# A change to a kernel

A Trainium2 kernel in Tile for eight cores. Each change is traced through the code before it is run; then its result is given, and at the end why.

## The inputs

From the reference program:

~~~python
kernel_name = 'mk_xattn_seq_d2_seqx_r8_6285d1'
~~~

The reference program's inputs, by name, type and shape, before any split over the cores:

~~~text
x: bfloat16 [4, 256, 512]
ctx_4096: bfloat16 [4, 1601, 512]
fside_BxSxS_0: bfloat16 [4, 256, 256]
~~~

## The kernel

This version passes the check below.

~~~python
from contextlib import ExitStack
from concourse import bass, mybir
from concourse.libnrt import get_dma_mask_from_physical, PhysicalAddress, logical_to_physical_core_id
from concourse.masks import make_identity
F32 = mybir.dt.float32
BF16 = mybir.dt.bfloat16
ACT = mybir.ActivationFunctionType
OP = mybir.AluOpType
POOL = mybir.EngineType.Pool
SP = mybir.EngineType.SP
ACTE = mybir.EngineType.Activation
BIG = -(2.0**100)
NODE = 128
def input_shard_spec():
    b = (("core_a", "core_b"), None, None)
    return {"x": b, "ctx_4096": b}
def _target(arm, rank):
    lg = arm.logical
    dst = lg - lg % 8 + rank
    phys = logical_to_physical_core_id(dst % NODE, arm.node_id_4 & 1, trn_type="TRN2")
    pa = PhysicalAddress.from_phys(phys)
    assert phys // 8 == arm.pa.phys // 8
    return pa, get_dma_mask_from_physical(arm.pa.phys, phys)
def _mask_from(arm, src, dst):
    lg = arm.logical - arm.logical % 8
    phys = [
        logical_to_physical_core_id((lg + r) % NODE, arm.node_id_4 & 1, trn_type="TRN2") for r in (src, dst)
    ]
    return get_dma_mask_from_physical(*phys)
def _arms(tc, *engines):
    for arm in tc.SwitchCoreId(list(engines), n=2 * NODE):
        yield arm, arm.logical % 8
def kernel(tc, ins, outs):
    nc = tc.nc
    x, ctx, w = ins["x"], ins["ctx_4096"], ins["fside_BxSxS_0"]
    out = outs[0]
    with (
        tc.sbuf_pool(name="const", bufs=1) as const,
        tc.sbuf_pool(name="work", bufs=2) as work,
        tc.psum_pool(name="ps", bufs=1) as ps,
        ExitStack() as stack,
    ):
        c_sb = const.tile([128, 12, 512], BF16, name="c_sb")
        c_tail = const.tile([128, 512], BF16, name="c_tail")
        x_sb = const.tile([128, 2, 256], BF16, name="x_sb")
        w_sb = const.tile([128, 4, 2, 256], BF16, name="w_sb")
        at_own = [const.tile([128, 4, 128], BF16, name=f"at_own{t}") for t in range(2)]
        zt = [[const.tile([128, 256], BF16, name=f"zt{b}_{t}") for t in range(2)] for b in range(8)]
        zp = [[const.tile([128, 256], BF16, name=f"zp{b}_{t}") for t in range(2)] for b in range(8)]
        s_own = const.tile([128, 2, 256], BF16, name="s_own")
        s_peer = const.tile([128, 2, 256], BF16, name="s_peer")
        mine = const.tile([128, 2, 256], BF16, name="mine")
        gat = [const.tile([128, 2, 256], BF16, name=f"gat{b}") for b in range(8)]
        cuts = [(0, 1), (1, 3), (3, 6), (6, 9), None, (9, 11), (11, 12)]
        main = ctx[0, 0:1536, :].rearrange("(p k) m -> p k m", k=12)
        for cut in cuts:
            if cut is None:
                nc.sync.dma_start(out=c_tail[0:65, :], in_=ctx[0, 1536:1601, :])
            else:
                nc.sync.dma_start(out=c_sb[:, cut[0] : cut[1], :], in_=main[:, cut[0] : cut[1], :])
        h_sp = nc.sync.partition_id() % 2
        xr = x[0].rearrange("(c p) n -> p c n", p=128)
        nc.sync.dma_start(out=x_sb[:], in_=xr[:, :, bass.ds(h_sp * 256, 256)])
        nc.sync.dma_start(out=w_sb[:], in_=w.rearrange("b (o p) i -> p b o i", p=128))
        h_pe = nc.tensor.partition_id() % 2
        h_act = nc.scalar.partition_id() % 2
        junk = const.tile([128, 512], BF16, name="junk")
        neg_half = const.tile([128, 128], BF16, name="neg_half")
        ident_f = const.tile([128, 128], F32, name="ident_f")
        ident = const.tile([128, 128], BF16, name="ident")
        big_i = const.tile([128, 128], BF16, name="big_i")
        nc.vector.memset(junk[:], 0.0)
        nc.vector.memset(neg_half[:], -0.5)
        make_identity(nc, ident_f[:])
        cc = stack.enter_context(
            tc.collective(
                replica_groups=[list(range(8))],
                shared_outs=[t[:] for z in zp for t in z] + [s_peer[:]] + [t[:] for t in gat],
                sems=25,
            )
        )
        z_sems, f_sems, s_sem = cc.sems[0:16], cc.sems[16:24], cc.sems[24]
        def send_pair(moves):
            for arm, rank in _arms(tc, POOL):
                pa, mask = _target(arm, rank ^ 1)
                for dst, src, sem in moves:
                    cc.remote_dma(
                        dst, src, remote_sem=sem, pid=pa.pnc, routing_id=pa.rid, dma_engine_mask=mask
                    )
            for dst, src, sem in moves:
                cc.wait_inc(sem, 16, acquire=[dst])
        banks = [f"bank{i}" for i in range(8)]
        def psum(i, shape, dt=F32):
            return ps.tile(shape, dt, name=f"ps{i}", tag=banks[i])
        stack.enter_context(
            tc.manual_schedule(
                engines={mybir.EngineType.PE, mybir.EngineType.DVE, mybir.EngineType.Activation}
            )
        )
        nc.vector.tensor_copy(ident[:], ident_f[:])
        nc.vector.tensor_scalar(out=big_i[:], in0=ident_f[:], scalar1=BIG, scalar2=None, op0=OP.mult)
        warm = psum(7, [128, 512])
        for _ in range(5):
            nc.tensor.matmul(warm[:], junk[:, 0:128], junk[:], start=True, stop=True)
        g = [psum(t, [128, 512]) for t in range(2)]
        sq = const.tile([128, 13, 256], F32, name="sq")
        nc.vector.memset(sq[:, 12, :], 0.0)
        def gram(k, first=False):
            c = c_sb[:, k, :] if k < 12 else c_tail[0:65, :]
            for t in range(2):
                nc.tensor.matmul(
                    g[t][:], c[:, bass.ds(h_pe * 256 + t * 128, 128)], c,
                    start=first, stop=False, skip_group_check=True,
                )
        def add(o, a, b):
            nc.vector.tensor_tensor(sq[:, o, :], sq[:, a, :], sq[:, b, :], op=OP.add)
        for cut in cuts:
            if cut is None:
                nc.scalar.square(sq[0:65, 12, :], c_tail[0:65, bass.ds(h_act * 256, 256)])
                gram(12)
            else:
                nc.scalar.square(sq[:, cut[0] : cut[1], :], c_sb[:, cut[0] : cut[1], bass.ds(h_act * 256, 256)])
                for k in range(*cut):
                    gram(k, first=(k == 0))
        add(0, 0, 1)
        add(0, 0, 2)
        add(0, 0, 3)
        add(0, 0, 4)
        add(0, 0, 5)
        add(6, 6, 7)
        add(0, 0, 8)
        add(0, 0, 6)
        add(0, 0, 12)
        add(0, 0, 9)
        add(0, 0, 10)
        add(0, 0, 11)
        nc.vector.tensor_copy(s_own[:, 0, :], sq[:, 0, :])
        nc.vector.tensor_tensor(s_own[:, 1, :], sq[:, 0, :], s_own[:, 0, :], op=OP.subtract)
        send_pair([(s_peer[:], s_own[:], s_sem)])
        for s, off in ((s_own, h_pe * 256), (s_peer, 256 - h_pe * 256)):
            for t in range(2):
                for q in range(2):
                    nc.tensor.matmul(
                        g[t][:, bass.ds(off, 256)], neg_half[:], s[:, q, :], start=False,
                        stop=(s is s_peer and q == 1), skip_group_check=True,
                    )
        wt = const.tile([128, 4, 2, 256], BF16, name="wt")
        def turn_w(b):
            tp = psum(6 + b % 2, [128, 2, 256], BF16)
            for i in range(2):
                for o in range(2):
                    nc.tensor.transpose(
                        tp[:, i, o * 128 : (o + 1) * 128], w_sb[:, b, o, i * 128 : (i + 1) * 128], ident[:]
                    )
            nc.scalar.copy(wt[:, b, :, :], tp[:])
        def lrelu(dst, src):
            nc.vector.scalar_tensor_tensor(out=dst, in0=src, scalar=0.01, in1=src, op0=OP.mult, op1=OP.max)
        pf = const.tile([128, 2, 128], BF16, name="pf")
        pq = const.tile([128, 2, 128], BF16, name="pq")
        for t, p in ((0, pf), (1, pq)):
            lrelu(p[:], x_sb[:, :, t * 128 : (t + 1) * 128])
        turn_w(0)
        pts = [psum(2 + t, [128, 2, 128]) for t in range(2)]
        for t in range(2):
            for o in range(2):
                nc.tensor.matmul(
                    pts[t][:, o, :], ident[:], x_sb[:, o, t * 128 : (t + 1) * 128],
                    start=(o == 0), stop=True, skip_group_check=True,
                )
        def adjacency():
            m8 = [work.tile([128, 8], F32, name="m8") for _ in range(2)]
            r = [work.tile([128, 512], BF16, name="r") for _ in range(2)]
            for t in range(2):
                nc.vector.max(out=m8[t][:], in_=g[t][:])
            for t in range(2):
                nc.vector.match_replace(
                    out=r[t][:], in_to_replace=m8[t][:], in_values=g[t][:], imm_value=BIG
                )
            for t in range(2):
                tp = psum(t, [128, 4, 128])
                for j in range(4):
                    off = (h_pe * 256 + j * 128) if j < 2 else (256 - h_pe * 256 + (j - 2) * 128)
                    nc.tensor.matmul(
                        tp[:, j, :], r[t][:, bass.ds(off, 128)], ident[:], start=(j == 0), stop=(j != t),
                        skip_group_check=True,
                    )
                    if j == t:
                        nc.tensor.matmul(
                            tp[:, j, :], ident[:], big_i[:], start=False, stop=True, skip_group_check=True
                        )
                nc.scalar.activation(at_own[t][:], tp[:], ACT.Relu, scale=1.0 / BIG)
        for blk in range(8):
            b = blk % 4
            zf = psum(4, [128, 256])
            zs = psum(5, [128, 256])
            if blk == 0:
                for z, p in ((zf, pf), (zs, pq)):
                    for i in range(2):
                        nc.tensor.matmul(z[:], p[:, i, :], wt[:, b, i, :], start=(i == 0), stop=(i == 1))
            else:
                xf = work.tile([128, 2, 128], BF16, name="xf")
                xs = work.tile([128, 128], BF16, name="xs")
                pos = work.tile([128, 128], BF16, name="pos")
                lin = work.tile([128, 128], BF16, name="lin")
                pf = work.tile([128, 2, 128], BF16, name="pfw")
                pq = work.tile([128, 128], BF16, name="pqw")
                nc.scalar.copy(xf[:], pts[0][:])
                nc.vector.tensor_scalar(
                    out=pos[:], in0=pts[1][:, 0, :], scalar1=0.99, scalar2=0.0, op0=OP.mult, op1=OP.max
                )
                nc.scalar.mul(lin[:], pts[1][:, 0, :], 0.01)
                lrelu(pf[:], xf[:])
                nc.scalar.copy(xs[:], pts[1][:, 1, :])
                lrelu(pq[:], xs[:])
                nc.tensor.matmul(zs[:], pos[:], wt[:, b, 0, :], start=True, stop=False)
                nc.tensor.matmul(zs[:], lin[:], wt[:, b, 0, :], start=False, stop=False)
                for i in range(2):
                    nc.tensor.matmul(zf[:], pf[:, i, :], wt[:, b, i, :], start=(i == 0), stop=(i == 1))
                nc.tensor.matmul(zs[:], pq[:], wt[:, b, 1, :], start=False, stop=True)
            (nc.scalar.mul if blk == 0 else nc.vector.tensor_scalar_mul)(zt[blk][0][:], zf[:], 1.0 / 9.0)
            nc.scalar.mul(zt[blk][1][:], zs[:], 1.0 / 9.0)
            send_pair([(zp[blk][t][:], zt[blk][t][:], z_sems[2 * blk + t]) for t in range(2)])
            if blk == 0:
                for q in range(1, 4):
                    turn_w(q)
                adjacency()
            zall = zt[blk] + zp[blk]
            if blk == 0:
                order = [(j, t) for t in range(2) for j in range(4)]
            else:
                order = [(0, 0), (0, 1), (1, 0), (1, 1), (2, 0), (3, 0), (2, 1), (3, 1)]
            for j, t in order:
                for o in range(2):
                    nc.tensor.matmul(
                        pts[t][:, o, :], zall[j][:, o * 128 : (o + 1) * 128], at_own[t][:, j, :],
                        start=False, stop=(j == 3), skip_group_check=True,
                    )
        nc.scalar.copy(mine[:, :, 0:128], pts[0][:])
        nc.vector.tensor_copy(mine[:, :, 128:256], pts[1][:])
        for arm, rank in _arms(tc, POOL, SP, ACTE):
            if rank == 0:
                for r in range(1, 8):
                    inc = _mask_from(arm, r, 0).bit_count()
                    cc.wait_inc(f_sems[r], inc, acquire=[gat[r][:]])
                order = [[2, 4, 6, 5], [3, 7], [1]]
                nc.sync.dma_start(out=out[0].rearrange("(o p) (h n) -> p h o n", p=128, h=2)[:, 0], in_=mine[:])
                for q, eng in zip(order, (nc.sync, nc.scalar, nc.gpsimd)):
                    for r in q:
                        dst = out[r // 2].rearrange("(o p) (h n) -> p h o n", p=128, h=2)
                        eng.dma_start(out=dst[:, r % 2], in_=gat[r][:])
            else:
                pa, mask = _target(arm, 0)
                cc.remote_dma(
                    gat[rank][:], mine[:], remote_sem=f_sems[rank], pid=pa.pnc,
                    routing_id=pa.rid, dma_engine_mask=mask,
                )
~~~

## The check

Each version is built for the chip and then run in the instruction-level simulator with its race detector on. The run must end, and the outputs must be finite and agree with the reference within bounds. A version can fail by a data race, a semaphore race, a deadlock, NaN or inf, wrong values, a read of memory that it has not written, or a refusal by the build. The simulator fills memory that was never written with NaN and refuses most reads of bytes that still belong to an earlier tile. Tile gives a tile its slot at its first write; tiles of one tag take their slots in the order in which the code first writes them, while other ready work may be reordered; a deadlock over slots is found when the kernel is built.

## Change 1, to the kernel above

~~~diff
--- before.py
+++ after.py
@@ -47,10 +47,10 @@
         at_own = [const.tile([128, 4, 128], BF16, name=f"at_own{t}") for t in range(2)]
         zt = [[const.tile([128, 256], BF16, name=f"zt{b}_{t}") for t in range(2)] for b in range(8)]
         zp = [[const.tile([128, 256], BF16, name=f"zp{b}_{t}") for t in range(2)] for b in range(8)]
-        s_own = const.tile([128, 2, 256], BF16, name="s_own")
-        s_peer = const.tile([128, 2, 256], BF16, name="s_peer")
+        s_own = [const.tile([128, 256], BF16, name=f"s_own{q}") for q in range(2)]
+        s_peer = [const.tile([128, 256], BF16, name=f"s_peer{q}") for q in range(2)]
         mine = const.tile([128, 2, 256], BF16, name="mine")
-        gat = [const.tile([128, 2, 256], BF16, name=f"gat{b}") for b in range(8)]
+        gat = [const.tile([128, 2, 256], BF16, name=f"gat{r}") for r in range(8)]
         cuts = [(0, 1), (1, 3), (3, 6), (6, 9), None, (9, 11), (11, 12)]
         main = ctx[0, 0:1536, :].rearrange("(p k) m -> p k m", k=12)
         for cut in cuts:
@@ -75,11 +75,11 @@
         cc = stack.enter_context(
             tc.collective(
                 replica_groups=[list(range(8))],
-                shared_outs=[t[:] for z in zp for t in z] + [s_peer[:]] + [t[:] for t in gat],
-                sems=25,
+                shared_outs=[t[:] for z in zp for t in z] + [t[:] for t in s_peer + gat[1:]],
+                sems=12,
             )
         )
-        z_sems, f_sems, s_sem = cc.sems[0:16], cc.sems[16:24], cc.sems[24]
+        z_sems, s_sems, f_sems = cc.sems[0:2], cc.sems[2:4], cc.sems[4:12]
         def send_pair(moves):
             for arm, rank in _arms(tc, POOL):
                 pa, mask = _target(arm, rank ^ 1)
@@ -122,31 +122,31 @@
                 nc.scalar.square(sq[:, cut[0] : cut[1], :], c_sb[:, cut[0] : cut[1], bass.ds(h_act * 256, 256)])
                 for k in range(*cut):
                     gram(k, first=(k == 0))
+        add(1, 1, 2)
+        add(3, 3, 4)
         add(0, 0, 1)
-        add(0, 0, 2)
+        add(3, 3, 5)
         add(0, 0, 3)
-        add(0, 0, 4)
-        add(0, 0, 5)
-        add(6, 6, 7)
+        nc.gpsimd.tensor_tensor(sq[:, 6, :], sq[:, 6, :], sq[:, 7, :], op=OP.add)
         add(0, 0, 8)
+        add(0, 0, 12)
+        add(9, 9, 10)
         add(0, 0, 6)
-        add(0, 0, 12)
+        add(9, 9, 11)
         add(0, 0, 9)
-        add(0, 0, 10)
-        add(0, 0, 11)
-        nc.vector.tensor_copy(s_own[:, 0, :], sq[:, 0, :])
-        nc.vector.tensor_tensor(s_own[:, 1, :], sq[:, 0, :], s_own[:, 0, :], op=OP.subtract)
-        send_pair([(s_peer[:], s_own[:], s_sem)])
-        for s, off in ((s_own, h_pe * 256), (s_peer, 256 - h_pe * 256)):
+        nc.vector.tensor_copy(s_own[0][:], sq[:, 0, :])
+        nc.vector.tensor_tensor(s_own[1][:], sq[:, 0, :], s_own[0][:], op=OP.subtract)
+        send_pair([(s_peer[q][:], s_own[q][:], s_sems[q]) for q in range(2)])
+        def norms(s, off, last):
             for t in range(2):
                 for q in range(2):
                     nc.tensor.matmul(
-                        g[t][:, bass.ds(off, 256)], neg_half[:], s[:, q, :], start=False,
-                        stop=(s is s_peer and q == 1), skip_group_check=True,
+                        g[t][:, bass.ds(off, 256)], neg_half[:], s[q][:], start=False,
+                        stop=(last and q == 1), skip_group_check=True,
                     )
         wt = const.tile([128, 4, 2, 256], BF16, name="wt")
-        def turn_w(b):
-            tp = psum(6 + b % 2, [128, 2, 256], BF16)
+        def turn_w(b, bank):
+            tp = psum(bank, [128, 2, 256], BF16)
             for i in range(2):
                 for o in range(2):
                     nc.tensor.transpose(
@@ -155,18 +155,19 @@
             nc.scalar.copy(wt[:, b, :, :], tp[:])
         def lrelu(dst, src):
             nc.vector.scalar_tensor_tensor(out=dst, in0=src, scalar=0.01, in1=src, op0=OP.mult, op1=OP.max)
-        pf = const.tile([128, 2, 128], BF16, name="pf")
-        pq = const.tile([128, 2, 128], BF16, name="pq")
-        for t, p in ((0, pf), (1, pq)):
-            lrelu(p[:], x_sb[:, :, t * 128 : (t + 1) * 128])
-        turn_w(0)
-        pts = [psum(2 + t, [128, 2, 128]) for t in range(2)]
+        p0 = [const.tile([128, 2, 128], BF16, name=f"p0_{t}") for t in range(2)]
         for t in range(2):
-            for o in range(2):
-                nc.tensor.matmul(
-                    pts[t][:, o, :], ident[:], x_sb[:, o, t * 128 : (t + 1) * 128],
-                    start=(o == 0), stop=True, skip_group_check=True,
-                )
+            lrelu(p0[t][:], x_sb[:, :, t * 128 : (t + 1) * 128])
+        norms(s_own, h_pe * 256, False)
+        turn_w(0, 4)
+        turn_w(1, 5)
+        norms(s_peer, 256 - h_pe * 256, True)
+        turn_w(2, 6)
+        turn_w(3, 7)
+        xf_ps = psum(2, [128, 2, 128])
+        xc_ps = psum(3, [128, 128])
+        xd_ps = psum(6, [128, 128])
+        xps = [[xf_ps[:, 0, :], xf_ps[:, 1, :]], [xc_ps[:], xd_ps[:]]]
         def adjacency():
             m8 = [work.tile([128, 8], F32, name="m8") for _ in range(2)]
             r = [work.tile([128, 512], BF16, name="r") for _ in range(2)]
@@ -177,77 +178,86 @@
                     out=r[t][:], in_to_replace=m8[t][:], in_values=g[t][:], imm_value=BIG
                 )
             for t in range(2):
-                tp = psum(t, [128, 4, 128])
+                tps = [psum(t, [128, 4, 128])] if t == 0 else [psum(1, [128, 2, 128]), psum(7, [128, 2, 128])]
+                per = 4 // len(tps)
                 for j in range(4):
                     off = (h_pe * 256 + j * 128) if j < 2 else (256 - h_pe * 256 + (j - 2) * 128)
+                    dst = tps[j // per][:, j % per, :]
                     nc.tensor.matmul(
-                        tp[:, j, :], r[t][:, bass.ds(off, 128)], ident[:], start=(j == 0), stop=(j != t),
+                        dst, r[t][:, bass.ds(off, 128)], ident[:], start=(j % per == 0), stop=(j != t),
                         skip_group_check=True,
                     )
                     if j == t:
-                        nc.tensor.matmul(
-                            tp[:, j, :], ident[:], big_i[:], start=False, stop=True, skip_group_check=True
-                        )
-                nc.scalar.activation(at_own[t][:], tp[:], ACT.Relu, scale=1.0 / BIG)
+                        nc.tensor.matmul(dst, ident[:], big_i[:], start=False, stop=True, skip_group_check=True)
+                if t == 0:
+                    nc.scalar.activation(at_own[0][:], tps[0][:], ACT.Relu, scale=1.0 / BIG)
+                else:
+                    nc.scalar.activation(at_own[1][:, 0:2, :], tps[0][:], ACT.Relu, scale=1.0 / BIG)
+                    nc.vector.tensor_scalar(
+                        out=at_own[1][:, 2:4, :], in0=tps[1][:], scalar1=1.0 / BIG, scalar2=0.0,
+                        op0=OP.mult, op1=OP.max,
+                    )
         for blk in range(8):
             b = blk % 4
             zf = psum(4, [128, 256])
             zs = psum(5, [128, 256])
             if blk == 0:
-                for z, p in ((zf, pf), (zs, pq)):
+                for z, p in ((zf, p0[0]), (zs, p0[1])):
                     for i in range(2):
                         nc.tensor.matmul(z[:], p[:, i, :], wt[:, b, i, :], start=(i == 0), stop=(i == 1))
-            else:
-                xf = work.tile([128, 2, 128], BF16, name="xf")
-                xs = work.tile([128, 128], BF16, name="xs")
-                pos = work.tile([128, 128], BF16, name="pos")
-                lin = work.tile([128, 128], BF16, name="lin")
-                pf = work.tile([128, 2, 128], BF16, name="pfw")
-                pq = work.tile([128, 128], BF16, name="pqw")
-                nc.scalar.copy(xf[:], pts[0][:])
+                nc.scalar.mul(zt[blk][0][:], zf[:], 1.0 / 9.0)
+            else:
+                xa, xb, xd, pos, lin, pa, pb, pd = (
+                    work.tile([128, 128], BF16, name=n) for n in ("xa", "xb", "xd", "pos", "lin", "pa", "pb", "pd")
+                )
+                nc.scalar.copy(xa[:], xps[0][0])
+                nc.scalar.copy(xb[:], xps[0][1])
                 nc.vector.tensor_scalar(
-                    out=pos[:], in0=pts[1][:, 0, :], scalar1=0.99, scalar2=0.0, op0=OP.mult, op1=OP.max
-                )
-                nc.scalar.mul(lin[:], pts[1][:, 0, :], 0.01)
-                lrelu(pf[:], xf[:])
-                nc.scalar.copy(xs[:], pts[1][:, 1, :])
-                lrelu(pq[:], xs[:])
+                    out=pos[:], in0=xps[1][0], scalar1=0.99, scalar2=0.0, op0=OP.mult, op1=OP.max
+                )
+                nc.scalar.copy(xd[:], xps[1][1])
+                nc.scalar.mul(lin[:], xps[1][0], 0.01)
+                lrelu(pa[:], xa[:])
+                lrelu(pb[:], xb[:])
+                lrelu(pd[:], xd[:])
                 nc.tensor.matmul(zs[:], pos[:], wt[:, b, 0, :], start=True, stop=False)
+                nc.tensor.matmul(zf[:], pa[:], wt[:, b, 0, :], start=True, stop=False)
                 nc.tensor.matmul(zs[:], lin[:], wt[:, b, 0, :], start=False, stop=False)
-                for i in range(2):
-                    nc.tensor.matmul(zf[:], pf[:, i, :], wt[:, b, i, :], start=(i == 0), stop=(i == 1))
-                nc.tensor.matmul(zs[:], pq[:], wt[:, b, 1, :], start=False, stop=True)
-            (nc.scalar.mul if blk == 0 else nc.vector.tensor_scalar_mul)(zt[blk][0][:], zf[:], 1.0 / 9.0)
+                nc.tensor.matmul(zf[:], pb[:], wt[:, b, 1, :], start=False, stop=True)
+                nc.tensor.matmul(zs[:], pd[:], wt[:, b, 1, :], start=False, stop=True)
+                nc.vector.tensor_scalar_mul(zt[blk][0][:], zf[:], 1.0 / 9.0)
             nc.scalar.mul(zt[blk][1][:], zs[:], 1.0 / 9.0)
-            send_pair([(zp[blk][t][:], zt[blk][t][:], z_sems[2 * blk + t]) for t in range(2)])
+            send_pair([(zp[blk][t][:], zt[blk][t][:], z_sems[t]) for t in range(2)])
             if blk == 0:
-                for q in range(1, 4):
-                    turn_w(q)
+                for t in range(2):
+                    for o in range(2):
+                        nc.tensor.matmul(
+                            xps[t][o], ident[:], x_sb[:, o, t * 128 : (t + 1) * 128],
+                            start=(t + o != 1 or t == 1), stop=True, skip_group_check=True,
+                        )
                 adjacency()
             zall = zt[blk] + zp[blk]
             if blk == 0:
                 order = [(j, t) for t in range(2) for j in range(4)]
             else:
-                order = [(0, 0), (0, 1), (1, 0), (1, 1), (2, 0), (3, 0), (2, 1), (3, 1)]
+                order = [(j, t) for j in range(4) for t in range(2)]
             for j, t in order:
                 for o in range(2):
                     nc.tensor.matmul(
-                        pts[t][:, o, :], zall[j][:, o * 128 : (o + 1) * 128], at_own[t][:, j, :],
+                        xps[t][o], zall[j][:, o * 128 : (o + 1) * 128], at_own[t][:, j, :],
                         start=False, stop=(j == 3), skip_group_check=True,
                     )
-        nc.scalar.copy(mine[:, :, 0:128], pts[0][:])
-        nc.vector.tensor_copy(mine[:, :, 128:256], pts[1][:])
+        nc.scalar.copy(mine[:, :, 0:128], xf_ps[:])
+        nc.vector.tensor_copy(mine[:, 0, 128:256], xc_ps[:])
+        nc.vector.tensor_copy(mine[:, 1, 128:256], xd_ps[:])
         for arm, rank in _arms(tc, POOL, SP, ACTE):
             if rank == 0:
                 for r in range(1, 8):
-                    inc = _mask_from(arm, r, 0).bit_count()
-                    cc.wait_inc(f_sems[r], inc, acquire=[gat[r][:]])
-                order = [[2, 4, 6, 5], [3, 7], [1]]
-                nc.sync.dma_start(out=out[0].rearrange("(o p) (h n) -> p h o n", p=128, h=2)[:, 0], in_=mine[:])
-                for q, eng in zip(order, (nc.sync, nc.scalar, nc.gpsimd)):
-                    for r in q:
+                    cc.wait_inc(f_sems[r], _mask_from(arm, r, 0).bit_count(), acquire=[gat[r][:]])
+                for ranks, eng in (((0, 2, 5, 3), nc.sync), ((1, 4, 6, 7), nc.scalar)):
+                    for r in ranks:
                         dst = out[r // 2].rearrange("(o p) (h n) -> p h o n", p=128, h=2)
-                        eng.dma_start(out=dst[:, r % 2], in_=gat[r][:])
+                        eng.dma_start(out=dst[:, r % 2], in_=gat[r][:] if r else mine[:])
             else:
                 pa, mask = _target(arm, 0)
                 cc.remote_dma(
~~~

### Trace

1. The diff in order, hunk by hunk.
 - `s_own` and `s_peer` become two [128,256] BF16 tiles each.
 - `gat` is the same eight tiles. `shared_outs` loses `gat[0]` and gains both `s_peer` tiles.
 - `sems=25` becomes 12: `z_sems` has 2, `s_sems` 2, `f_sems` 8.
 - The `sq` sum is reordered, with one add on GpSimd.
 - The norm exchange becomes two moves. `norms` becomes a function, called before and after `turn_w` 0 and 1.
 - `turn_w` takes banks 4, 5, 6, 7. X accumulators go to banks 2, 3 and 6. Adjacency t=1 uses banks 1 and 7.
 - Block work is cut into [128,128] tiles `xa`, `xb`, `xd`, `pos`, `lin`, `pa`, `pb`, `pd`.
 - `send_pair` uses `z_sems[t]` in every block.
 - X is seeded after block 0's send. The final copies and output queues change.

2. Does the new sum keep all 13 slices? 1 gets 1+2; 3 gets 3+4; 0 gets 0+1+2; 3 gets 3+4+5; 0 gets 0..5; 6 gets 6+7; then 8 and 12 enter 0; 9 gets 9+10; 0 takes 6 (with 7); 9 takes 11; 0 takes 9. Every index 0..12 enters once. Rows 65..127 of slice 12 are zero from the memset.

3. Is `nc.gpsimd.tensor_tensor` legal? Its operands are F32 in SBUF, no PSUM. Its inputs come from the `cut` (6,9) square on ScalarE, and `add(0, 0, 6)` reads its output on VectorE. All go through tile `sq`, so tracked dependencies order them. It precedes `send_pair` on Pool and needs nothing from that send.

4. Are the norms still correct? Bits on banks 0 and 1 were set by `gram(0, first=True)`, which covers 512 columns. `norms` uses `start=False`, so it adds. `neg_half` times both halves of the hi/lo split is added for own and then peer columns. This agrees with the old arithmetic.

5. PSUM tags.
 - Bank 4: `turn_w(0,4)`, then `zf`. Bank 5: `turn_w(1,5)`, then `zs`.
 - Bank 6: `turn_w(2,6)`, then `xd_ps`. Bank 7: `warm`, `turn_w(3,7)`, then the second adjacency tile.
 - Each earlier tile's last reader is a ScalarE copy placed before the next tile's first write. The copies need only `w_sb` and the transposes, so no cycle forms.
 - Bank 1: `g[1]` is last read by `match_replace`, written before the t=1 adjacency matmuls. Closed.

6. Seed flags: `start=(t + o != 1 or t == 1)`. (0,0) True; (0,1) False; (1,0) True; (1,1) True. Bank 2 is cleared once, and its second half then finds clear bits and overwrites. Banks 3 and 6 each have one start. The Trainium skill's PSUM page describes exactly this idiom for groups on disjoint columns. Later matmuls with `start=False` accumulate.

7. Adjacency t=1: `per`=2. j=0 starts bank 1, j=1 does not and takes the diagonal matmul; j=2 starts bank 7, j=3 does not. Outputs cover `at_own[1]` slices 0:2 on ScalarE and 2:4 on VectorE. The VectorE op computes max(x/BIG, 0), the same as Relu with scale. For t=0, `per`=4, as before.

8. Names: `pa` in the block loop is a work tile, while `send_pair` binds its own local `pa`. The final section rebinds `pa` from `_target` before using it. `gat[0]` is neither shared nor read, since `gat[r][:] if r else mine[:]` takes `mine`. Senders have rank 1..7, all in `shared_outs`. `f_sems[1..7]` each have one sender and one wait.

9. The ping-pong semaphores: `z_sems[t]` with `cc.wait_inc(sem, 16, acquire=[dst])`. Block 0: the peer adds 16 to the local `z_sems[0]` and `z_sems[1]`. Block 1: the peer adds 16 to the same two. Can block 1's increments arrive while block 0's wait is still open? What must the peer have before sending block 1?
 - The peer's `zt[1]` depends on its `xps`, which depends on its `zp[0]`, which this core sent.
 - This core's Pool runs, in order: send `zp[0][0]`, send `zp[0][1]`, wait `z_sems[0]`, wait `z_sems[1]`.
 - The peer needs only the two sends. Nothing that it needs comes after this core's waits.

10. So the peer may legally go on to block 1 once this core's block 0 sends have landed, with this core's block 0 wait unfinished. Is the peer's own block 0 transfer finished by then? `zt[1]` is another tile than `zt[0]`, so no buffer reuse forces completion. The Trainium skill's DMA page says that engines finish independently and that with two DMAs in flight on one semaphore the later one's early engine completions can fill the count of the earlier. With engine A done with blocks 0 and 1 and engine B not done with block 0, the wait for 16 can pass on mixed increments, and `zp[0][t]` can be read partly stale.

11. Does something at block 2 or 7 close it? Block 2's send by the peer needs this core's block 1 send, which follows this core's block 0 waits. Thus the lead is bounded at one block. That is still one too many: 1 against 0, 4 against 3, 7 against 6 all share the counter. The two entries of `z_sems` alternate by `t`, not by block parity, so adjacent blocks are not separated. In the old text `z_sems[2 * blk + t]` gave every transfer its own counter.

12. Are `s_sems` affected? Each gets one transfer and one wait. No.

13. Final copies: bank 2 whole, bank 3 and bank 6 fill `mine` columns and both o slices. The output order (0,2,5,3) and (1,4,6,7) covers all ranks once. Closed.

14. Weighing: arithmetic, banks and engine order close. The remaining fault is the reused `z_sems[t]`: from block 1 on, an incoming increment is unordered with the preceding block's wait on the same semaphore. The missing order exists on every schedule, so a detector that reasons on ordering should meet it at the first two blocks, ahead of any stale data. The uncertainty is whether the detector treats increments from one sender's queue as ordered. The forecast is a semaphore race.

Verdict before the run: it fails with a semaphore race (chance of passing: 25 in 100).

### Result

The version failed with a semaphore race.

~~~text
concourse.bass_interp.WorkerRaceCondition: Worker process crashed during simulation: 3 (exit code 1), 5 (exit code 1), 6 (exit code 1), 8 (exit code 1)
Worker 3 raised bass_rust.SemaphoreRace: PE (I-6195) waits for semaphore $101 collective_0_88 >= 16, which can be met by core 3 (I-822) (incremented it to 16) and also by core 3 (I-1406) (incremented it to 32): on hardware the wait may pass after either.
(The other workers' errors are in this exception's `raised`, and on stderr.)
~~~

## Trying a fix

Step 10 found it: I-822 (to 16) and I-1406 (to 32), both by core 3, are likely blocks 0 and 1 on one `z_sems[t]`, and PE waits for 16. Step 11's one-block lead shows the need: adjacent blocks on separate counters. Selecting by block parity costs only two more.

~~~diff
--- before.py
+++ after.py
@@ -77,8 +77,8 @@
                 replica_groups=[list(range(8))],
                 shared_outs=[t[:] for z in zp for t in z] + [t[:] for t in s_peer + gat[1:]],
-                sems=12,
+                sems=14,
             )
         )
-        z_sems, s_sems, f_sems = cc.sems[0:2], cc.sems[2:4], cc.sems[4:12]
+        z_sems, s_sems, f_sems = cc.sems[0:4], cc.sems[4:6], cc.sems[6:14]
         def send_pair(moves):
             for arm, rank in _arms(tc, POOL):
@@ -228,5 +228,5 @@
                 nc.vector.tensor_scalar_mul(zt[blk][0][:], zf[:], 1.0 / 9.0)
             nc.scalar.mul(zt[blk][1][:], zs[:], 1.0 / 9.0)
-            send_pair([(zp[blk][t][:], zt[blk][t][:], z_sems[t]) for t in range(2)])
+            send_pair([(zp[blk][t][:], zt[blk][t][:], z_sems[2 * (blk % 2) + t]) for t in range(2)])
             if blk == 0:
                 for t in range(2):
~~~

A counter now returns after two blocks. The peer's block n+2 send needs its reads of this core's block n+1, whose both halves are computed after PE has read both halves of `zp[n]`. That increment therefore follows the block n wait. The slices total 4 + 2 + 8 = 14. What remains is whether the detector follows that chain through the peer, and whether the halted run hid a wrong value. Both seem unlikely. Chance of passing: 88 in 100.

The patched version passed the check.

The run confirms that four `z_sems` slots chosen by parity end the report and that no second fault hid behind it; the patched version was not run on a chip. This cures the race and adds no wait. It gives up only two of the thirteen slots saved: 14 instead of 12, against 25 before the change. `s_sems` and `f_sems` take at most one transfer a slot, so no other place needs mending. No hunk was run alone.

## Why change 1 failed

For DMA increments such as these, a wait for at least a count is safe only if each increment beyond that count is ordered after the wait, or after the increments that the wait counted. The rule comes from how waits for at least a count work, and the message applies it. Before the change `z_sems[2 * blk + t]` gave every transfer its own slot, so no later increment existed. After the change the peer's block 1 increment waits for this core's block 0 sends and the peer's own compute, but it is ordered neither after this core's block 0 wait nor after the peer's block 0 increments.

The Trainium skill's DMA page warns of mixed counts when two DMAs on one semaphore are in flight together. The code does not rule that overlap out: before the peer's block 1 send must lie the arrival of this core's block 0 transfers and a block of compute, but not the end of the peer's own block 0 transfer. The message reports the missing order; no run shows a stale read.

The trace in hindsight. The forecast was right. Step 11 decided it, with step 9's question: the peer may lead by one block, and both blocks share a slot. Step 9 is false in "This core's Pool runs, in order: send `zp[0][0]`, send `zp[0][1]`, wait `z_sems[0]`, wait `z_sems[1]`": `wait_inc` as called in this kernel holds no engine, and the message shows PE waiting. Its conclusion survives, since the peer's block 1 still does not need that wait. Step 11's bound of one block holds through the PE reads of `zp[0]`, and the patched version relies on it. The doubt in step 14, whether one sender's increments count as ordered, is settled: both increments are named under core 3 and were reported. Step 10's stale read is not shown by any run. Step 5 is false in "Each earlier tile's last reader is a ScalarE copy" for `warm` on bank 7, which nothing reads; `turn_w(3,7)` follows its matmuls on the same TensorE queue, so the conclusion about the banks stands.

To carry over. When a change makes successive peer exchanges share a semaphore, check for each wait whether the sender's next increment on that slot is ordered after the wait, or after the increments that the wait counted; either is enough. In this two-way exchange the lead is one block, so one slot for each `t` in all blocks is too few and alternating by block parity is enough.
